# A change to a kernel

A Trainium2 kernel in raw Bass. Each change is traced through the code before it is run; then its result is given, and at the end why.

## The inputs

From the reference program:

~~~python
kernel_name = 'mk_seq_preln_d1_jaxref_r4_4f9719'
~~~

The reference program's inputs, by name, type and shape:

~~~text
L0_attn_x: float32 [8, 512, 256]
L0_attn_Wq: float32 [256, 256]
L0_attn_bq: float32 [256]
L0_attn_Wk: float32 [256, 256]
L0_attn_bk: float32 [256]
L0_attn_Wv: float32 [256, 256]
L0_attn_bv: float32 [256]
L0_attn_Wo: float32 [256, 256]
L0_attn_bo: float32 [256]
L0_ffn_gate_w: float32 [16, 256]
L0_ffn_Wg: float32 [16, 1024, 256]
L0_ffn_Wu: float32 [16, 1024, 256]
L0_ffn_Wd: float32 [16, 256, 1024]
L0_ffn_Sg: float32 [512, 256]
L0_ffn_Su: float32 [512, 256]
L0_ffn_Sd: float32 [256, 512]
~~~

## The kernel

This version passes the check below. Parts that the changes do not touch are left out, as marked.

~~~python
from contextlib import ExitStack
import numpy as np
import concourse.bass as bass
from concourse import mybir
F32 = mybir.dt.float32
F32R = mybir.dt.float32r
BF16 = mybir.dt.bfloat16
I32 = mybir.dt.int32
U32 = mybir.dt.uint32
ALU = mybir.AluOpType
ACT = mybir.ActivationFunctionType
AX = mybir.AxisListType.X
P = 128
B, S, D = 8, 512, 256
T = B * S
NH, DH = 16, 16
WIN = 64
KD = D // P
NT = S // P
E, I, IS = 16, 1024, 512
CAP = T * 2 // E
BITS = 30
PER = BITS // (B - 2)
CT = CAP // P
KI, KS_ = I // P, IS // P
EPS = 1e-5
SCALE = DH ** -0.5
NEG = -1e30
HQ = 4
# ... lines 30 to 39 stand in the diff
    return isinstance(step, int) and step < n
def wait_alone(eng, tally, sem, value):
    eng.wait_ge(sem, value)
    eng.sem_inc(tally[eng.engine], 1)
def build(nc, d):
    with ExitStack() as ctx:
        def sem(name):
# ... lines 47 to 53 stand in the diff
        d["ht"] = scratch("h_t", (B, P, KD, S))
        ident = ctx.enter_context(nc.sbuf_tensor("ident", [P, P], F32))
        bias = ctx.enter_context(nc.sbuf_tensor("bias_qk", [P, 2, KD], F32))
        eps = ctx.enter_context(nc.sbuf_tensor("eps", [P, 1], F32))
# ... lines 58 to 67 stand in the diff
        att.close()
        mlp(nc, d, sem, tally, ident, eps)
def mlp(nc, d, sem, tally, ident, eps):
    TT = T // P
    with ExitStack() as ctx:
        def sb(name, shape, dt=F32):
            return ctx.enter_context(nc.sbuf_tensor(name, shape, dt))
        group = sb("group", [P, TT, E, CT], BF16)
# ... lines 76 to 81 left out
        before = sb("before", [P, P])
        lists = ExpertLists(nc, ctx, sem, pm, group, wparts)
        with ExitStack() as early:
            ht_b = early.enter_context(nc.sbuf_tensor("ht_b", [P, 3, 2, KD, S], F32R))
        weights = ExpertWeights(nc, ctx, sem)
        front(nc, d, sem, tally, ident, eps, group, wparts, pm, probs, seg, cur, blk, before, lists, weights, ht_b)
        weights.place_parts(nc, ctx)
        experts(nc, d, sem, tally, ident, lists, weights)
def project(nc, d, sem, tally, ident, bias, eps, ks, qs, vs, mask, ident16):
    with ExitStack() as ctx:
        def sb(name, shape, dt=F32):
            return ctx.enter_context(nc.sbuf_tensor(name, shape, dt))
        w32 = sb("wqkv", [P, 3, KD, D])
        w_hi = sb("wqkv_hi", [P, 3, KD, D], F32R)
        w_lo = sb("wqkv_lo", [P, 3, KD, D], F32R)
        bv = sb("bv", [P, D])
        x = sb("x", [P, 2, NT, D])
        xn = sb("xn", [P, 2, NT, D])
        stats = sb("stats", [P, NT, 6])
        mv = sb("mv", [P, NT, 2])
        std = sb("std", [P, NT])
# ... lines 103 to 110 stand in the diff
        w_in = sem("p_w_in")
        i_in = sem("p_i_in")
        m_in = sem("p_m_in")
        x_in = [sem("p_x_in0"), sem("p_x_in1")]
        whi = sem("p_whi")
        ready = sem("p_ready")
# ... lines 117 to 121 left out
        xn_s = sem("p_xn")
        tr_s = sem("p_tr")
        thi_s = sem("p_thi")
        tlo_s = sem("p_tlo")
# ... lines 126 to 131 stand in the diff
        with nc.Block() as block:
            @block.sync
            def _(sp):
                sp.dma_start(x[:, 0], d["x"][0]).then_inc(x_in[0], 16)
                sp.dma_start(ident[:], d["ident"]).then_inc(i_in, 16)
                for n, w in enumerate(("Wq", "Wk", "Wv")):
                    sp.dma_start(w32[:, n], d[w]).then_inc(w_in, 16)
                sp.dma_start(bias[:, 0], d["bq"]).then_inc(w_in, 16)
                sp.dma_start(bias[:, 1], d["bk"]).then_inc(w_in, 16)
                sp.dma_start(bv[:], d["bv"]).then_inc(w_in, 16)
                sp.dma_start(x[:, 1], d["x"][1]).then_inc(x_in[1], 16)
                sp.dma_start(m32[:], d["mask"]).then_inc(m_in, 16)
                def step(i, h, more):
                    b = i * 2 + h
# ... lines 146 to 154 stand in the diff
                step(B // 2 - 1, 0, False)
                step(B // 2 - 1, 1, False)
                for h in range(2):
                    sp.wait_ge(out_s[h], 16 * (B // 2))
            @block.gpsimd
            def _(pool):
                pool.memset(eps[:], EPS).then_inc(ready, 1)
# ... lines 162 to 176 stand in the diff
                def std_of(b):
                    act.wait_ge(mv_s, b * NT + NT)
                    act.activation(std[:], mv[:, :, 1], ACT.Sqrt, bias=eps[:, 0:1]).then_inc(std_s, 1)
                def hi_parts(b, h):
                    act.wait_ge(tr_s, b + 1)
                    act.activation(xt_hi[:, h], ps_t[:], ACT.Copy).then_inc(thi_s, 1)
                def qk_hi(b, h, first):
                    for n in range(4):
                        act.wait_ge(qk_s, b * 4 + (n + 1))
# ... lines 186 to 192 stand in the diff
                act.activation(w_hi[:], w32[:], ACT.Copy).then_inc(whi, 1)
                hi_parts(0, 0)
                def step(b, h, first, more):
                    if more:
                        std_of(b + 1)
                    qk_hi(b, h, first)
                    if more:
# ... lines 200 to 202 left out
                with act.Fori(1, B // 2 - 1) as i:
# ... lines 204 to 208 left out
            def _(dve):
                def norm(i, h, b, first):
# ... lines 211 to 213 left out
                    for t in range(NT):
                        wait_alone(dve, tally, stat_s, b * NT + (t + 1))
# ... lines 216 to 219 left out
                    if not first:
                        dve.wait_ge(tr_s, b - 1)
                    for t in range(NT):
                        last = dve.tensor_scalar(xn[:, h, t], x[:, h, t], mv[:, t, 0:1], rstd[:, t:t + 1],
                                                 ALU.subtract, ALU.mult)
                    last.then_inc(xn_s, 1)
                def lo_parts(b, h):
                    dve.wait_ge(thi_s, b + 1)
                    dve.tensor_tensor(xt_lo[:, h], ps_t[:], xt_hi[:, h].bitcast(F32),
                                      ALU.subtract).then_inc(tlo_s, 1)
                def qk_lo(b, h):
# ... lines 231 to 238 stand in the diff
                        dve.wait_ge(v_s, b * 2 + (n + 1))
                        dve.tensor_tensor(vs[:, bass.ds(b * NT + 2 * n, 2), :], ps_v[:, n],
                                          bv[:].unsqueeze(1).to_broadcast([P, 2, D]), ALU.add).then_inc(vev_s, 1)
# ... lines 242 to 259 left out
            def _(pe):
# ... lines 261 to 268 left out
                def q_and_k(b, h, first):
                    pe.wait_ge(tlo_s, b + 1)
                    for n in range(4):
                        w, m = n // 2, n % 2
                        if not first:
                            pe.wait_ge(qlo_s, b * 4 + (n - 3))
# ... lines 275 to 281 left out
                def v(b, h, first):
                    for n in range(2):
# ... lines 284 to 293 left out
                        last.then_inc(v_s, 1)
# ... lines 295 to 297 left out
                def step(b, h, first, more):
                    q_and_k(b, h, first)
                    if more:
                        transposes(b + 1, 1 - h, False)
                    v(b, h, first)
                step(0, 0, True, True)
                step(1, 1, False, True)
                with pe.Fori(1, B // 2 - 1) as i:
                    step(i * 2, 0, False, True)
                    step(i * 2 + 1, 1, False, True)
                step(B - 2, 0, False, True)
                step(B - 1, 1, False, False)
def attend(nc, d, sem, tally, ks, qs, vs, mask, ident16):
# ... lines 311 to 344 stand in the diff
        out_s = [sem("a_out0"), sem("a_out1")]
# ... lines 346 to 602 stand in the diff
    GPS = 3
    sw32 = weights.w32[:, 0:SWC]
    wo32 = weights.w32[:, SWC:SWC + KD * D].rearrange("p (k n) -> p k n", k=KD)
    ga32 = weights.w32[:, SWC + KD * D:SWC + KD * (D + E)].rearrange("p (k n) -> p k n", k=KD)
    DC = NH * S // P
    with ExitStack() as ctx:
        def sb(name, shape, dt=F32):
            return ctx.enter_context(nc.sbuf_tensor(name, shape, dt))
        x1 = sb("x1", [P, T // P, D])
# ... lines 612 to 620 left out
        junk = sb("junk", [P, S], BF16)
# ... lines 622 to 643 left out
        with ExitStack() as late:
            def sl(name, shape):
                return late.enter_context(nc.sbuf_tensor(name, shape, F32))
# ... lines 647 to 653 left out
        ot = sb("ot", [P, 2, KD, S])
# ... lines 655 to 673 left out
        rden_s = sem("o_rden")
        rden_out = sem("o_rden_out")
# ... lines 676 to 702 left out
        y_s = sem("s_y")
        yev_s = sem("s_yev")
        out_s = [sem("s_out0"), sem("s_out1")]
# ... lines 706 to 730 left out
        with nc.Block() as block:
            @block.sync
            def _(sp):
                def load_ot(b):
                    if b >= 2:
                        sp.wait_ge(otlo_s, b - 1)
                    for k in range(KD):
                        for u in range(UB // KD):
                            src = d["ot"][b, k * (UB // KD) + u].rearrange("(h r) q -> h r q", r=32)[:, 0:DH]
# ... lines 740 to 778 left out
                def store(b):
                    sp.wait_ge(yev_s, b * NT + NT)
                    sp.dma_start(d["out"].rearrange("(b t p) n -> b p t n", t=NT, p=P)[b],
                                 x1[:, b * NT:(b + 1) * NT]).then_inc(out_s[b % 2], 16)
# ... lines 783 to 792 left out
            def _(pool):
                def parts(b):
# ... lines 795 to 842 left out
                rest = gl[:].rearrange("p q j e -> p (q j e)")
# ... lines 844 to 1394 left out
class ExpertLists:
    COLS = CT * 5
    PARTS = 4
    SLOTS = 3
    TILES = T // P
    def __init__(self, nc, stack, sem, pm, group, wparts):
        def sb(name, shape, dt=F32):
            return stack.enter_context(nc.sbuf_tensor(name, shape, dt))
# ... lines 1403 to 1452 left out
    def gather(self, pool, tally, rows, e, s, tiles=range(CT)):
# ... lines 1454 to 1457 left out
class ExpertWeights:
    COLS = 3 * KD * I
# ... lines 1460 to 1465 left out
    def place_parts(self, nc, stack):
        self.hi = stack.enter_context(nc.sbuf_tensor("w_hi", [P, 2, self.COLS], F32R))
        self.lo = stack.enter_context(nc.sbuf_tensor("w_lo", [P, 2, self.COLS], F32R))
    def load(self, sp, d, e, n):
        cs = slice(n * KD * I, (n + 1) * KD * I)
        sp.dma_start(self.w32[:, cs], d["We"][e, :, cs]).then_inc(self.in_s[n], 16)
# ... lines 1472 to 1481 left out
def experts(nc, d, sem, tally, ident, lists, weights):
    w_hi, w_lo, wlo_s = weights.hi, weights.lo, weights.lo_s
    with ExitStack() as ctx:
        def sb(name, shape, dt=F32):
            return ctx.enter_context(nc.sbuf_tensor(name, shape, dt))
# ... lines 1487 to 1493 left out
        SLOTS = lists.SLOTS
# ... lines 1495 to 1513 left out
        y_s = sem("e_y")
        ys_s = sem("e_ys")
        sc_s = sem("e_scatter")
        def steps_of(w):
            return -(-(w + 1) * KD * I // weights.STEP)
        with nc.Block() as block:
# ... lines 1520 to 1526 left out
            def _(pool):
                lists.gather(pool, tally, d["hn"], 0, 0, range(CT // 2, CT))
                for e in range(E):
                    for m in range(KI):
                        pool.wait_ge(hhi_s, e * KI + (m + 1))
                        pool.tensor_tensor(h_lo[:, m], h32[:, (e * KI + m) % HB], h_hi[:, m].bitcast(F32),
                                           ALU.subtract).then_inc(hlo_s, 1)
                        if m == LISTED and e + 1 < E:
                            wait_alone(pool, tally, tr_s, e + 1)
                            lists.gather(pool, tally, d["hn"], e + 1, (e + 1) % SLOTS)
                    for c in range(CT):
                        wait_alone(pool, tally, ys_s, e * CT + (c + 1))
                        if c == 0 and e > 0:
                            wait_alone(pool, tally, sc_s, e * (16 * CT))
                        pool.indirect_dma_start(d["out"], bass.IndirectOffsetOnAxis(ap=idx[:, e % SLOTS, c:c + 1], axis=0),
                                                ys[:, e % 2, c], None, compute_op=ALU.add).then_inc(sc_s, 16)
                pool.wait_ge(sc_s, E * 16 * CT)
            @block.scalar
            def _(act):
                def x_hi(e):
                    act.wait_ge(tr_s, e + 1)
                    for k in range(KD):
                        act.activation(xt_hi[:, k], ps_t[:, k], ACT.Copy).then_inc(xhi_s, 1)
# ... lines 1550 to 1552 left out
                for e in range(E):
                    s, more = e % 2, e + 1 < E
                    for m in range(KI):
                        act.wait_ge(gu_s, e * KI + (m + 1))
                        if e > 0 or m >= 2:
                            act.wait_ge(h_s, e * KI + (m - 1))
                        act.activation(ge[:, m % 2], ps_gu[:, m % 2, 0], ACT.Gelu).then_inc(gelu_s, 1)
                        if e > 0 and m == 0:
                            act.wait_ge(y_s, e * CT)
                        if more and m < KI - 1:
                            weights.hi_part(act, e + 1, 1 - s, m)
                        act.wait_ge(h_s, e * KI + (m + 1))
                        act.activation(h_hi[:, m], h32[:, (e * KI + m) % HB], ACT.Copy).then_inc(hhi_s, 1)
# ... lines 1566 to 1568 left out
                    for c in range(CT):
                        act.wait_ge(y_s, e * CT + (c + 1))
                        if c == 0:
                            act.wait_ge(lists.wt_s, e + 1)
                            if e > 1:
                                act.wait_ge(sc_s, (e - 1) * (16 * CT))
                        act.activation(ys[:, s, c], ps_y[:, c % 2, 0:D], ACT.Copy,
                                       scale=wt[:, e % SLOTS, c:c + 1]).then_inc(ys_s, 1)
            @block.vector
            def _(dve):
# ... lines 1579 to 1593 left out
                for e in range(E):
                    s, more = e % 2, e + 1 < E
                    for m in range(KI):
                        dve.wait_ge(gelu_s, e * KI + (m + 1))
                        if e * KI + m >= HB:
                            dve.wait_ge(hlo_s, e * KI + m + 1 - HB)
                        dve.tensor_tensor(h32[:, (e * KI + m) % HB], ge[:, m % 2], ps_gu[:, m % 2, 1], ALU.mult).then_inc(h_s, 1)
                        if m == LISTED and more:
                            if e > 1:
                                dve.wait_ge(sc_s, (e - 1) * (16 * CT))
                                dve.wait_ge(ys_s, (e - 1) * CT)
# ... lines 1605 to 1612 left out
            def _(pe):
                def transposes(e):
                    pe.wait_ge(lists.xg_in, e * (16 * CT) + 16 * CT)
# ... lines 1616 to 1620 left out
                for e in range(E):
                    s, more = e % 2, e + 1 < E
                    pe.wait_ge(wlo_s, e * KI + steps_of(1))
                    pe.wait_ge(xlo_s, e + 1)
                    for m in range(KI):
                        if e > 0 or m >= 2:
                            pe.wait_ge(h_s, e * KI + (m - 1))
# ... lines 1628 to 1634 left out
                        if m == (0 if e else LISTED) and more:
                            lists.product(pe, e + 1, ps_t[:, 0, 0:lists.COLS])
                        if m == MOVED and more:
# ... lines 1638 to 1663 stand in the diff
        return np.ascontiguousarray(w.reshape(-1, P, w.shape[-1]).transpose(1, 0, 2))
    def rows_e(w):
        return np.ascontiguousarray(w.reshape(w.shape[0], -1, P, w.shape[-1]).transpose(0, 2, 1, 3))
    g = {k.split("_", 2)[-1]: np.asarray(v) for k, v in a.items()}
    out = {"x": np.ascontiguousarray(g["x"].reshape(B, NT, P, D).transpose(0, 2, 1, 3))}
    for n in ("Wq", "Wk", "Wv", "Wo"):
        out[n] = rows(g[n])
    for n in ("bq", "bk"):
        out[n] = np.ascontiguousarray(g[n].reshape(KD, P).T)
    for n in ("bv", "bo"):
        out[n] = np.ascontiguousarray(np.broadcast_to(g[n], (P, D)))
# ... lines 1675 to 1704 left out
~~~

## The check

Each version is built for the chip and then run in the instruction-level simulator with its race detector on. The run must end, and the outputs must be finite and agree with the reference within bounds. A version can fail by a data race, a semaphore race, a deadlock, NaN or inf, wrong values, a read of memory that it has not written, or a refusal by the build. The simulator fills memory that was never written with NaN and refuses most reads of bytes that still belong to an earlier tile.

## Change 1, to the kernel above

~~~diff
--- before.py
+++ after.py
@@ -30,10 +30,17 @@
 UB = NH // HQ
 NU = B * UB
 VW = 32
-M_ROW = 96
+M_ROW = 48
+RING = 3
+ZC = P + 1
+ZS = NT * ZC
 LO = [0] + [P * i - WIN for i in range(1, NT)]
 HI = [S] + [min(P * i + P + WIN, S) for i in range(1, NT)]
 W = [h - l for l, h in zip(LO, HI)]
+WZ = [w + 2 for w in W]
+SIDE = ZC + 1
+FAR = [0, WIN + SIDE, WIN, WIN]
+UPPER = [0, SIDE, SIDE, ZC]
 def three(h_l, h_r, l_l, l_r):
     return ((h_l, h_r), (h_l, l_r), (l_l, h_r))
 def is_peeled(step, n):
@@ -47,7 +54,7 @@
             return ctx.enter_context(nc.semaphore(name))
         def scratch(name, shape):
             return nc.dram_tensor(name, shape, F32).ap()
-        d["qk"] = scratch("qk_parts", (B, 4, D, S))
+        d["qk"] = scratch("qk_parts", (B, 4, D, ZS))
         d["ot"] = scratch("attn_t", (B, UB, P, S))
         d["rden"] = scratch("rden", (B, NH, S))
         d["hn"] = scratch("h_rows", (T, D))
@@ -58,10 +65,10 @@
         tally = {nc.vector.engine: sem("tally_dve"), nc.gpsimd.engine: sem("tally_pool"),
                  nc.sync.engine: sem("tally_sp")}
         att = ctx.enter_context(ExitStack())
-        ks = att.enter_context(nc.sbuf_tensor("ks", [P, UB, HQ, S], F32R))
-        qs = att.enter_context(nc.sbuf_tensor("qs", [P, UB, HQ, S], F32R))
+        ks = att.enter_context(nc.sbuf_tensor("ks", [P, UB, HQ // 2, ZS], F32R))
+        qs = att.enter_context(nc.sbuf_tensor("qs", [P, UB, HQ // 2, ZS], F32R))
         v = att.enter_context(nc.sbuf_tensor("v", [P, B * NT, D], F32))
-        mask = att.enter_context(nc.sbuf_tensor("mask16", [P, S + 2 * P], BF16))
+        mask = att.enter_context(nc.sbuf_tensor("mask16", [P, S + WZ[1]], BF16))
         ident16 = att.enter_context(nc.sbuf_tensor("ident16", [P, P], BF16))
         project(nc, d, sem, tally, ident, bias, eps, ks, qs, v, mask, ident16)
         attend(nc, d, sem, tally, ks, qs, v, mask, ident16)
@@ -103,8 +110,8 @@
         rstd = sb("rstd", [P, NT])
         xt_hi = sb("xt_hi", [P, 2, KD, S], F32R)
         xt_lo = sb("xt_lo", [P, 2, KD, S], F32R)
-        qk = sb("qk", [P, 2, 4, KD, S], F32R)
-        m32 = sb("mask32", [P, S + 2 * P])
+        qk = sb("qk", [P, 2, 4, KD, NT, ZC], F32R)
+        m32 = sb("mask32", [P, S + WZ[1]])
         ps_t = ctx.enter_context(nc.psum_tensor("ps_t", [P, KD, S], F32))
         ps_qk = ctx.enter_context(nc.psum_tensor("ps_qk", [P, 4, S], F32))
         ps_v = ctx.enter_context(nc.psum_tensor("ps_v", [P, 2, 2, D], F32))
@@ -126,6 +133,7 @@
         qk_s = sem("p_qk")
         qhi_s = sem("p_qhi")
         qlo_s = sem("p_qlo")
+        z_s = sem("p_z")
         v_s = sem("p_v")
         vev_s = sem("p_vev")
         out_s = [sem("p_out0"), sem("p_out1")]
@@ -146,9 +154,9 @@
                     if more:
                         sp.wait_ge(xn_s, b + 1)
                         sp.dma_start(x[:, h], d["x"][b + 2]).then_inc(x_in[h], 16)
-                    sp.wait_ge(qlo_s, b * 4 + 4)
+                    sp.wait_ge(z_s, b + 1)
                     sp.dma_start(d["qk"][b].rearrange("c (m p) q -> p c m q", p=P),
-                                 qk[:, h].bitcast(F32)).then_inc(out_s[h], 16)
+                                 qk[:, h].rearrange("p c m k i -> p c m (k i)").bitcast(F32)).then_inc(out_s[h], 16)
                 with sp.Fori(0, B // 2 - 1) as i:
                     step(i, 0, True)
                     step(i, 1, True)
@@ -162,15 +170,17 @@
                 pool.wait_ge(ready, 1)
                 pool.memset(qs[:].bitcast(F32), 0.0).then_inc(ready, 1)
                 pool.wait_ge(ready, 2)
-                pool.memset(ks[:].bitcast(F32), 0.0).then_inc(ready, 1)
+                pool.memset(ks[:].bitcast(F32), 1.0).then_inc(ready, 1)
                 pool.wait_ge(ready, 3)
-                pool.memset(ks[M_ROW:M_ROW + 2].bitcast(F32), 1.0).then_inc(ready, 1)
-                pool.wait_ge(ready, 4)
                 pool.wait_ge(m_in, 16)
                 pool.tensor_copy(mask[:], m32[:]).then_inc(ready, 1)
                 pool.wait_ge(i_in, 16)
                 pool.tensor_copy(ident16[:], ident[:]).then_inc(ready, 1)
-                pool.wait_ge(ready, 6)
+                pool.wait_ge(ready, 5)
+                for b in range(B):
+                    pool.wait_ge(qlo_s, b * 4 + 4)
+                    rows = qk[:, b % 2].rearrange("p c m k i -> p (c m) k i")
+                    pool.tensor_copy(rows[:, :, :, P], rows[:, :, 0, 0:1].to_broadcast([P, 4 * KD, NT])).then_inc(z_s, 1)
             @block.scalar
             def _(act):
                 act.wait_ge(ready, 1)
@@ -186,7 +196,7 @@
                         if n == 0 and not first:
                             act.wait_ge(out_s[h], b * 8 - 8 * h)
                         w, m = n // 2, n % 2
-                        act.activation(qk[:, h, 2 * w, m], ps_qk[:, n], ACT.Identity,
+                        act.activation(qk[:, h, 2 * w, m, :, 0:P], ps_qk[:, n].rearrange("p (k i) -> p k i", i=P), ACT.Identity,
                                        bias=bias[:, w, m:m + 1]).then_inc(qhi_s, 1)
                 std_of(0)
                 act.wait_ge(w_in, 16 * 6)
@@ -231,8 +241,8 @@
                     for n in range(4):
                         w, m = n // 2, n % 2
                         dve.wait_ge(qhi_s, b * 4 + (n + 1))
-                        dve.scalar_tensor_tensor(out=qk[:, h, 2 * w + 1, m], in0=ps_qk[:, n],
-                                                 scalar=bias[:, w, m:m + 1], in1=qk[:, h, 2 * w, m].bitcast(F32),
+                        dve.scalar_tensor_tensor(out=qk[:, h, 2 * w + 1, m, :, 0:P], in0=ps_qk[:, n].rearrange("p (k i) -> p k i", i=P),
+                                                 scalar=bias[:, w, m:m + 1], in1=qk[:, h, 2 * w, m, :, 0:P].bitcast(F32),
                                                  op0=ALU.add, op1=ALU.subtract).then_inc(qlo_s, 1)
                 def v_out(b):
                     for n in range(2):
@@ -311,34 +321,28 @@
     with ExitStack() as ctx:
         def sb(name, shape, dt=F32):
             return ctx.enter_context(nc.sbuf_tensor(name, shape, dt))
-        SL = UB
         vx = sb("vx", [P, 2, NT, HQ * VW])
-        mx = sb("mx", [P, 2, HQ, NT])
-        far = sb("far", [1, HQ])
-        nm = sb("nm", [P, 2, HQ * NT], F32R)
+        mx = sb("mx", [P, 2, 2, 2, NT])
+        nm = sb("nm", [P, 2, 2, 2 * NT], F32R)
         mt = sb("mt", [P, 2, 32])
-        pt = [sb(f"pt{i}", [P, 2, HQ, W[i]]) for i in range(NT)]
-        pq = sb("pq", [P, 2, HQ, NT - 1])
+        junk = sb("junk_s", [P, RING, S], BF16)
+        pt = [sb(f"pt{i}", [P, 2, HQ, S if i == 0 else 2 * SIDE]) for i in range(NT)]
         on = sb("on", [P, 2, S])
         DC = NH * S // P
         den = sb("den", [P, DC])
-        ps_s = ctx.enter_context(nc.psum_tensor("ps_s", [P, 2, 2 * S], F32))
-        ps_p = ctx.enter_context(nc.psum_tensor("ps_p", [P, 2, S], F32))
-        ps_x = ctx.enter_context(nc.psum_tensor("ps_x", [P, 2, HQ, NT - 1, 2], F32))
-        key0, query0 = ps_x[:, 0], ps_x[:, 1]
+        ps_s = ctx.enter_context(nc.psum_tensor("ps_s", [P, RING, S], F32))
+        ps_p = ctx.enter_context(nc.psum_tensor("ps_p", [P, 2, 2, S], F32))
         ps_o = ctx.enter_context(nc.psum_tensor("ps_o", [P, S], F32))
-        qk_in = [sem(f"a_qk_in{s}") for s in range(SL)]
+        qk_in = [sem(f"a_qk_in{s}") for s in range(UB)]
         ones_s = sem("a_ones")
         v_s = sem("a_v")
-        m_in = [sem(f"a_m_in{s}") for s in range(SL)]
+        m_in = [sem(f"a_m_in{s}") for s in range(UB)]
         sc_s = sem("a_sc")
         mx_s = sem("a_mx")
-        mk_s = sem("a_mk")
         neg_s = sem("a_neg")
         mt_s = sem("a_mt")
         st_s = sem("a_st")
         exp_s = sem("a_exp")
-        q0_s = sem("a_q0")
         av_s = sem("a_av")
         sel_s = sem("a_sel")
         nrm_s = sem("a_nrm")
@@ -346,257 +350,233 @@
         den_in = sem("a_den_in")
         rden_s = sem("a_rden")
         rden_out = sem("a_rden_out")
-        GROUPS = [(0, h, 2) for h in range(0, HQ, 2)] + [(j, 0, HQ) for j in range(1, NT)]
-        TJOBS = [(0, h, 1) for h in range(HQ)] + [(i, h, 2) for i in range(1, NT) for h in range(0, HQ, 2)]
-        GJ, SJ = len(GROUPS), len(TJOBS)
-        EOF = [sum(j[0] < i for j in TJOBS) for i in range(NT + 1)]
+        SCORES = [(j, h) for j in range(NT) for h in range(HQ)]
+        TJOBS = [(i, p) for i in range(NT) for p in range(HQ // 2)]
+        SG, SJ = len(SCORES), len(TJOBS)
         N0 = P + WIN
         MK = P // 32
-        def after(b, t, n):
-            return b + (t + n) // UB, (t + n) % UB
+        LOADS, MROWS = 12, 2 * MK + 4
+        def whole(tile):
+            return tile.rearrange("p (k c) -> p k c", c=ZC)[:, :, 0:P]
+        def window(tile, n):
+            return tile[:, ZC * n - WIN - 1:ZC * n - WIN - 1 + WZ[n]]
+        def tile_of(tile, n):
+            return tile[:, ZC * n:ZC * n + P]
         with nc.Block() as block:
             @block.gpsimd
             def _(pool):
-                def window(b, t, i):
-                    wait_alone(pool, tally, exp_s, b * (UB * SJ) + (t * SJ + EOF[i + 1]))
-                    for lo, hi, sign in ((0, P, 1), (P, W[i], -1)):
-                        part = pt[i][:, t % 2, :, lo:hi]
-                        last = pool.affine_select(out=part, in_=part, pattern=[[0, HQ], [sign, hi - lo]],
-                                                  compare_op=ALU.is_ge, fill=0.0, base=0, channel_multiplier=-sign)
+                def near_only(u, i):
+                    pool.wait_ge(exp_s, u * SJ + 2 * (i + 1))
+                    for n in range(W[i] // WIN):
+                        first, sign = (n * (WIN + 1), 1) if n < 2 else (UPPER[i] + (n - 2) * (WIN + 1), -1)
+                        part = pt[i][:, u % 2, :, first:first + WIN]
+                        last = pool.affine_select(out=part, in_=part, pattern=[[0, HQ], [sign, WIN]], compare_op=ALU.is_ge,
+                                                  fill=0.0, base=sign * (n % 2) * WIN, channel_multiplier=-sign)
                     last.then_inc(sel_s, 1)
-                def take_v(b, t, fresh):
-                    if not fresh:
-                        wait_alone(pool, tally, av_s, b * UB + (t - 1))
-                    src = vs[:, bass.ds(b * NT, NT), t * HQ * DH:(t + 1) * HQ * DH].rearrange("p n (h c) -> p n h c", c=DH)
-                    dst = vx[:, t % 2].rearrange("p n (h c) -> p n h c", c=VW)[:, :, :, 0:DH]
+                def take_v(u):
+                    b, t = u // UB, u % UB
+                    if u >= 2:
+                        pool.wait_ge(av_s, u - 1)
+                    src = vs[:, b * NT:(b + 1) * NT, t * HQ * DH:(t + 1) * HQ * DH].rearrange("p n (h c) -> p n h c", c=DH)
+                    dst = vx[:, u % 2].rearrange("p n (h c) -> p n h c", c=VW)[:, :, :, 0:DH]
                     pool.tensor_copy(dst, src).then_inc(v_s, 1)
                 pool.memset(vx[:], 1.0).then_inc(ones_s, 1)
                 pool.wait_ge(ones_s, 1)
-                for t in range(UB):
-                    take_v(0, t, t < 2)
+                for u in range(NU):
+                    take_v(u)
                     for i in range(1, NT):
-                        window(0, t, i)
-                with pool.Fori(1, B) as b:
-                    for t in range(UB):
-                        take_v(b, t, False)
-                        for i in range(1, NT):
-                            window(b, t, i)
+                        near_only(u, i)
             @block.sync
             def _(sp):
-                def load(b, t):
-                    def heads(part):
-                        return d["qk"][b, part, t * HQ * DH:(t + 1) * HQ * DH, :].rearrange("(h c) q -> c h q", c=DH)
-                    for row, part, dst in QK_ROWS:
-                        sp.dma_start(dst[row:row + DH, t].bitcast(F32), heads(part)).then_inc(qk_in[t], 16)
-                QK_ROWS = [(DH * r, part, dst) for dst, parts in ((qs, (0, 0, 1)), (ks, (2, 3, 2)))
-                           for r, part in enumerate(parts)]
-                def m_rows(b, t):
-                    sp.wait_ge(mt_s, b * UB + (t + 1))
-                    for k in range(MK):
-                        dst = qs[M_ROW:M_ROW + 2, t].rearrange("c h (j k i) -> c (h j) k i", j=NT, i=32)[:, :, k]
-                        sp.dma_start(dst.bitcast(F32), mt[32 * k:32 * k + 32, t % 2]).then_inc(m_in[t], 16)
-                def store(b, t):
-                    wait_alone(sp, tally, nrm_s, b * UB + (t + 1))
-                    sp.dma_start(d["ot"][b, t], on[:, t % 2]).then_inc(out_s[t % 2], 16)
+                def load(u):
+                    b, t = u // UB, u % UB
+                    for dst, parts in ((qs, (0, 0, 1)), (ks, (2, 3, 2))):
+                        for n, part in enumerate(parts):
+                            heads = d["qk"][b, part, t * HQ * DH:(t + 1) * HQ * DH, :].rearrange(
+                                "(p r c) q -> r c p q", r=2, c=DH)
+                            for r in range(2):
+                                row = 64 * r + DH * n
+                                sp.dma_start(dst[row:row + DH, t].bitcast(F32), heads[r]).then_inc(qk_in[t], 16)
+                def m_rows(u):
+                    t = u % UB
+                    sp.wait_ge(mt_s, u + 1)
+                    for r in range(2):
+                        rows = qs[64 * r + M_ROW:64 * r + M_ROW + 2, t].bitcast(F32)
+                        for k in range(MK):
+                            dst = rows.rearrange("c p (j i) -> c (p j) i", j=NT)[:, :, 32 * k:32 * k + 32]
+                            sp.dma_start(dst, mt[32 * k + 16 * r:32 * k + 16 * r + 16, u % 2]).then_inc(m_in[t], 16)
+                        for z in (1, 2):
+                            sp.dma_start(rows[:, :, ZC * z + P:ZC * (z + 1)], mt[16 * r:16 * r + 16:NT, u % 2, 0:1],
+                                         allow_slow_non_contiguous=True).then_inc(m_in[t], 16)
+                def store(u):
+                    sp.wait_ge(nrm_s, u + 1)
+                    sp.dma_start(d["ot"][u // UB, u % UB], on[:, u % 2]).then_inc(out_s[u % 2], 16)
                 def load_den(b):
-                    wait_alone(sp, tally, out_s[1], b * (16 * UB // 2) + 16 * UB // 2)
+                    for s in range(2):
+                        sp.wait_ge(out_s[s], 16 * (UB // 2) * (b + 1))
                     src = d["ot"][b].rearrange("t (h r) (c i) -> t h r c i", r=32, i=DC)[:, :, DH]
                     sp.dma_start(den[:], src).then_inc(den_in, 16)
                 def store_rden(b):
-                    wait_alone(sp, tally, rden_s, b + 1)
+                    sp.wait_ge(rden_s, b + 1)
                     sp.dma_start(d["rden"][b].rearrange("h (c i) -> (h c) i", i=DC), den[:]).then_inc(rden_out, 16)
-                    wait_alone(sp, tally, rden_out, b * 16 + 16)
-                for t in range(UB):
-                    load(0, t)
-                m_rows(0, 0)
-                def body(b, t, load_next, first=False, peeled=False):
-                    if load_next or t < UB - 1:
-                        m_rows(*after(b, t, 1))
-                    if load_next:
-                        sp.wait_ge(st_s, b * (UB * SJ) + (t + 1) * SJ)
-                        load(b + 1, t)
-                    if not first:
-                        store(*after(b, t, -1))
-                    if t == 1 and not peeled:
+                    sp.wait_ge(rden_out, b * 16 + 16)
+                for u in range(UB):
+                    load(u)
+                m_rows(0)
+                for u in range(NU):
+                    b, t = u // UB, u % UB
+                    if u + 1 < NU:
+                        m_rows(u + 1)
+                    if u + UB < NU:
+                        sp.wait_ge(st_s, (u + 1) * SJ)
+                        load(u + UB)
+                    if u >= 1:
+                        store(u - 1)
+                    if b >= 1 and t == 1:
                         load_den(b - 1)
-                    if t == 3 and not peeled:
+                    if b >= 1 and t == 3:
                         store_rden(b - 1)
-                for t in range(UB):
-                    body(0, t, True, t == 0, True)
-                with sp.Fori(1, B - 1) as b:
-                    for t in range(UB):
-                        body(b, t, True)
-                for t in range(UB):
-                    body(B - 1, t, False)
-                store(B - 1, UB - 1)
+                store(NU - 1)
                 for h in range(2):
                     sp.wait_ge(out_s[h], 16 * NU // 2)
             @block.vector
             def _(dve):
-                def maxima(b, t, fresh):
-                    mxu = mx[:, t % 2]
-                    for g, (j, h, n) in enumerate(GROUPS):
-                        dve.wait_ge(sc_s, b * (UB * GJ) + (t * GJ + g + 1))
-                        if g == 0 and not fresh:
-                            dve.wait_ge(neg_s, b * (2 * UB) + (2 * t - 2))
-                        tile = ps_s[:, (t * GJ + g) % 2].rearrange("p (h q) -> p h q", h=n)
-                        last = dve.tensor_reduce(mxu[:, h:h + n, j], tile[:, :, 0:N0 if j == 0 else W[j]], AX, ALU.max)
-                        if j == 0:
-                            last = dve.tensor_reduce(far[:, h:h + n], tile[0:1, :, N0:S], AX, ALU.max)
-                        last.then_inc(mx_s, 1)
-                    dve.wait_ge(mx_s, b * (UB * GJ) + (t + 1) * GJ)
-                    dve.tensor_tensor(mxu[:, :, 1:NT], mxu[:, :, 1:NT], key0[:, :, :, 0], ALU.max).then_inc(mk_s, 1)
-                    dve.tensor_tensor(mxu[0:1, :, 0], mxu[0:1, :, 0], far[:], ALU.max).then_inc(mk_s, 1)
-                    dve.wait_ge(mk_s, b * (2 * UB) + (2 * t + 2))
-                    m = mxu.rearrange("p h j -> p (h j)")
-                    dve.tensor_scalar(nm[:, 0], m, -1.0, None, ALU.mult).then_inc(neg_s, 1)
-                    dve.wait_ge(neg_s, b * (2 * UB) + (2 * t + 1))
-                    dve.scalar_tensor_tensor(out=nm[:, 1], in0=m, scalar=-1.0, in1=nm[:, 0].bitcast(F32),
+                def maxima(u):
+                    if u >= 2:
+                        dve.wait_ge(neg_s, 2 * (u - 1))
+                    for g, (j, h) in enumerate(SCORES):
+                        dve.wait_ge(sc_s, u * SG + g + 1)
+                        n, m = (S, mask[:, 0:S]) if j == 0 else (WZ[j], mask[:, S:S + WZ[j]])
+                        dve.tensor_tensor_reduce(junk[:, (u * SG + g) % RING, 0:n], ps_s[:, (u * SG + g) % RING, 0:n], m, 1.0, -3e38, ALU.add, ALU.max,
+                                                 mx[:, u % 2, h % 2, h // 2, j:j + 1]).then_inc(mx_s, 1)
+                    dve.wait_ge(mx_s, (u + 1) * SG)
+                    m = mx[:, u % 2].rearrange("p r h j -> p r (h j)")
+                    dve.tensor_scalar(nm[:, :, 0], m, -1.0, None, ALU.mult).then_inc(neg_s, 1)
+                    dve.wait_ge(neg_s, 2 * u + 1)
+                    dve.scalar_tensor_tensor(out=nm[:, :, 1], in0=m, scalar=-1.0, in1=nm[:, :, 0].bitcast(F32),
                                              op0=ALU.mult, op1=ALU.subtract).then_inc(neg_s, 1)
-                    dve.wait_ge(neg_s, b * (2 * UB) + (2 * t + 2))
-                    if not fresh:
-                        pb, pt_ = after(b, t, -2)
-                        dve.wait_ge(m_in[pt_], (pb + 1) * 16 * MK)
-                    dve.transpose(mt[:, t % 2], nm[:].rearrange("p c m -> p (c m)").bitcast(F32)).then_inc(mt_s, 1)
+                    dve.wait_ge(neg_s, 2 * u + 2)
+                    if u >= 2:
+                        dve.wait_ge(m_in[(u - 2) % UB], ((u - 2) // UB + 1) * 16 * MROWS)
+                    dve.transpose(mt[:, u % 2], nm[:].rearrange("p r c m -> p (r c m)").bitcast(F32)).then_inc(mt_s, 1)
                 def reciprocals(b):
                     dve.wait_ge(den_in, b * 16 + 16)
                     dve.reciprocal(den[:], den[:]).then_inc(rden_s, 1)
-                for t in range(UB):
-                    maxima(0, t, t < 2)
-                maxima(1, 0, False)
-                with dve.Fori(1, B - 1) as b:
-                    for t in range(UB):
-                        maxima(*after(b, t, 1), False)
-                        if t == 3:
-                            reciprocals(b - 1)
-                for t in range(1, UB):
-                    maxima(B - 1, t, False)
+                for u in range(NU):
+                    maxima(u)
+                    if u >= 9 and u % UB == 1:
+                        reciprocals((u - 9) // UB)
                 reciprocals(B - 2)
             @block.scalar
             def _(act):
-                def out_rows(b, t, fresh):
-                    act.wait_ge(av_s, b * UB + (t + 1))
-                    if not fresh:
-                        act.wait_ge(out_s[t % 2], b * (16 * UB // 2) + 16 * (t // 2))
-                    act.activation(on[:, t % 2], ps_o[:], ACT.Copy).then_inc(nrm_s, 1)
-                def query0_exps(b, t, more):
-                    act.wait_ge(st_s, b * (UB * SJ) + (t + 1) * SJ)
-                    if more:
-                        act.wait_ge(mk_s, b * (2 * UB) + 2 * (t + 3))
-                    act.activation(pq[:, t % 2], query0[:, :, :, 0], ACT.Exp, scale=SCALE).then_inc(q0_s, 1)
-                def body(b, t, fresh, late, fresh_out=False, more=True, begun=True):
-                    for n, (i, h, nh) in enumerate(TJOBS):
-                        act.wait_ge(st_s, b * (UB * SJ) + (t * SJ + n + 1))
-                        if n == 0 and not fresh:
-                            act.wait_ge(av_s, b * UB + (t - 1))
-                        act.activation(pt[i][:, t % 2, h:h + nh],
-                                       ps_p[:, n % 2].rearrange("p (h q) -> p h q", h=nh)[:, :, 0:W[i]],
-                                       ACT.Exp, scale=SCALE).then_inc(exp_s, 1)
-                        if n == 1 and late:
-                            ob, ot = after(b, t, -2)
-                            out_rows(ob, ot, fresh_out)
-                        if n == 1 and begun:
-                            query0_exps(*after(b, t, -1), more)
-                for t in range(UB):
-                    body(0, t, t < 2, t >= 2, True, True, t > 0)
-                with act.Fori(1, B - 1) as b:
-                    for t in range(UB):
-                        body(b, t, False, True)
-                for t in range(UB):
-                    body(B - 1, t, False, True, False, t < UB - 1)
-                query0_exps(B - 1, UB - 1, False)
-                out_rows(B - 1, UB - 2, False)
-                out_rows(B - 1, UB - 1, False)
+                def out_rows(u):
+                    act.wait_ge(av_s, u + 1)
+                    if u >= 2:
+                        act.wait_ge(out_s[u % 2], 16 * (u // 2))
+                    act.activation(on[:, u % 2], ps_o[:], ACT.Copy).then_inc(nrm_s, 1)
+                for u in range(NU):
+                    for n, (i, p) in enumerate(TJOBS):
+                        act.wait_ge(st_s, u * SJ + n + 1)
+                        if n == 0 and u >= 2:
+                            act.wait_ge(av_s, u - 1)
+                        dst, src = pt[i][:, u % 2, 2 * p:2 * p + 2], ps_p[:, n % 2]
+                        if i in (1, 2):
+                            dst = dst.rearrange("p r (s c) -> p r s c", s=2)[:, :, :, 0:ZC]
+                            src = src[:, :, 0:2 * ZC].rearrange("p r (s c) -> p r s c", s=2)
+                        elif i == NT - 1:
+                            dst, src = dst[:, :, 0:WZ[i]], src[:, :, 0:WZ[i]]
+                        act.activation(dst, src, ACT.Exp, scale=SCALE).then_inc(exp_s, 1)
+                        if n == 0 and u >= 2:
+                            out_rows(u - 2)
+                out_rows(NU - 2)
+                out_rows(NU - 1)
             @block.tensor
             def _(pe):
-                def score_job(b, t, g, free):
-                    j, h0, nh = GROUPS[g]
+                def score(u, g):
+                    b, t = u // UB, u % UB
+                    j, h = SCORES[g]
+                    n = u * SG + g
                     if g == 0:
-                        pe.wait_ge(qk_in[t], b * 96 + 96)
-                    if free:
-                        pe.wait_ge(mx_s, b * (UB * GJ) + (t * GJ + g - 1))
-                    for c in range(nh):
-                        h = h0 + c
-                        q = qs[0:M_ROW, t, h, j * P:(j + 1) * P]
-                        m_off = 0 if j == 0 else S
-                        tile = ps_s[:, (t * GJ + g) % 2].rearrange("p (h q) -> p h q", h=nh)[:, c]
-                        masked = N0 if j == 0 else W[j]
-                        pe.matmul(tile[:, 0:masked], ident16[:], mask[:, m_off:m_off + masked], start=True, stop=False,
-                                  skip_group_check=True)
-                        last = pe.matmul(tile[:, 0:W[j]], q, ks[0:M_ROW, t, h, LO[j]:HI[j]], start=False, stop=True,
-                                         skip_group_check=True)
-                        if j > 0:
-                            last = pe.matmul(key0[:, h, j - 1], q, ks[0:M_ROW, t, h, 0:2], start=True, stop=True,
-                                             skip_group_check=True)
-                    last.then_inc(sc_s, 1)
-                def st_job(b, t, n, free):
-                    i, h0, nh = TJOBS[n]
+                        pe.wait_ge(qk_in[t], (b + 1) * 16 * LOADS)
+                    if n >= RING:
+                        pe.wait_ge(mx_s, n + 1 - RING)
+                    rows = slice(64 * (h % 2), 64 * (h % 2) + M_ROW)
+                    q = tile_of(qs[rows, t, h // 2], j)
+                    k = ks[rows, t, h // 2]
+                    k = whole(k) if j == 0 else window(k, j)
+                    out = ps_s[:, n % RING]
+                    out = out.rearrange("p (k c) -> p k c", c=P) if j == 0 else out[:, 0:WZ[j]]
+                    pe.matmul(out, q, k, start=True, stop=True).then_inc(sc_s, 1)
+                def exponents(u, n):
+                    b, t = u // UB, u % UB
+                    i, p = TJOBS[n]
                     if n == 0:
-                        pe.wait_ge(m_in[t], (b + 1) * 16 * MK)
-                    if free:
-                        pe.wait_ge(exp_s, b * (UB * SJ) + (t * SJ + n - 1))
-                    for c in range(nh):
-                        h = h0 + c
-                        k = ks[:, t, h, i * P:(i + 1) * P]
-                        out = ps_p[:, n % 2].rearrange("p (h q) -> p h q", h=nh)[:, c]
+                        pe.wait_ge(m_in[t], (b + 1) * 16 * MROWS)
+                    if u * SJ + n >= 2:
+                        pe.wait_ge(exp_s, u * SJ + n - 1)
+                    if i == 0:
+                        for r in range(2):
+                            pe.matmul(ps_p[:, n % 2, r, 0:N0], ident16[:], mask[:, 0:N0], start=True, stop=False,
+                                      skip_group_check=True)
+                    for r in range(2):
+                        rows = slice(64 * r, 64 * r + 64)
+                        k = tile_of(ks[rows, t, p], i)
+                        q, out = qs[rows, t, p], ps_p[:, n % 2, r]
                         if i == 0:
-                            pe.matmul(out[:, 0:N0], ident16[:], mask[:, 0:N0], start=True, stop=False, skip_group_check=True)
-                            last = pe.matmul(out, k, qs[:, t, h], start=False, stop=True, skip_group_check=True)
+                            last = pe.matmul(out.rearrange("p (k c) -> p k c", c=P), k, whole(q), start=False,
+                                             stop=True, skip_group_check=True)
                         else:
-                            pe.matmul(out[:, 0:W[i]], k, qs[:, t, h, LO[i]:HI[i]], start=True, stop=True,
-                                      skip_group_check=True)
-                            last = pe.matmul(query0[:, h, i - 1], k, qs[:, t, h, 0:2], start=True, stop=True,
-                                             skip_group_check=True)
+                            last = pe.matmul(out[:, 0:WZ[i]], k, window(q, i), start=True, stop=True)
                     last.then_inc(st_s, 1)
-                def times_v(b, t, i, first):
+                def near(rows, v, p, i):
+                    out = ps_o[rows, LO[i]:HI[i]]
+                    if i < NT - 1:
+                        pe.matmul(out.rearrange("p (k c) -> p k c", c=WIN), v,
+                                  p.rearrange("p (k c) -> p k c", c=WIN + 1)[:, :, 0:WIN],
+                                  start=False, stop=True, skip_group_check=True)
+                    else:
+                        pe.matmul(out[:, 0:WIN], v, p[:, 0:WIN], start=False, stop=True, skip_group_check=True)
+                        pe.matmul(out[:, WIN:W[i]], v, p[:, WIN + 1:W[i] + 1], start=False, stop=True, skip_group_check=True)
+                def times_v(u, i):
+                    s = u % 2
                     if i == 0:
-                        pe.wait_ge(exp_s, b * (UB * SJ) + (t + 1) * SJ)
-                        pe.wait_ge(v_s, b * UB + (t + 1))
-                        if not first:
-                            pe.wait_ge(nrm_s, b * UB + t)
+                        pe.wait_ge(exp_s, (u + 1) * SJ)
+                        pe.wait_ge(v_s, u + 1)
+                        if u >= 1:
+                            pe.wait_ge(nrm_s, u)
                     else:
-                        pe.wait_ge(sel_s, b * (UB * (NT - 1)) + (t * (NT - 1) + i))
-                        if i == 1:
-                            pe.wait_ge(q0_s, b * UB + (t + 1))
-                    n = N0 if i == 0 else W[i]
+                        pe.wait_ge(sel_s, u * (NT - 1) + i)
                     for h in range(HQ):
-                        last = pe.matmul(ps_o[32 * h:32 * h + 32, LO[i]:LO[i] + n], vx[:, t % 2, i, h * VW:(h + 1) * VW],
-                                         pt[i][:, t % 2, h, 0:n], start=i == 0, stop=True, skip_group_check=True)
+                        rows, v = slice(32 * h, 32 * h + 32), vx[:, s, i, h * VW:(h + 1) * VW]
+                        if i == 0:
+                            pe.matmul(ps_o[rows, 0:N0], v, pt[0][:, s, h, 0:N0], start=True, stop=True, skip_group_check=True)
+                        else:
+                            near(rows, v, pt[i][:, s, h], i)
                     for h in range(HQ):
-                        rows = slice(32 * h, 32 * h + 32)
-                        v = vx[:, t % 2, i, h * VW:(h + 1) * VW]
+                        rows, v = slice(32 * h, 32 * h + 32), vx[:, s, i, h * VW:(h + 1) * VW]
                         if i == 0:
-                            last = pe.matmul(ps_o[rows, N0:S], v[0:1], pt[0][0:1, t % 2, h, N0:S], start=False, stop=True,
+                            last = pe.matmul(ps_o[rows, N0:S], v[0:1], pt[0][0:1, s, h, N0:S], start=False, stop=True,
                                              skip_group_check=True)
                         else:
-                            last = pe.matmul(ps_o[rows, 0:1], v, pq[:, t % 2, h, i - 1:i], start=False, stop=True,
+                            z = FAR[i]
+                            last = pe.matmul(ps_o[rows, 0:1], v, pt[i][:, s, h, z:z + 1], start=False, stop=True,
                                              skip_group_check=True)
                     if i == NT - 1:
                         last.then_inc(av_s, 1)
-                def body(b, t, more, first=False, second=False):
-                    for g in range(GJ):
-                        if g == 2 and not first:
-                            pe.wait_ge(q0_s, b * UB + t)
-                        if more and g < GJ - 1:
-                            score_job(*after(b, t, 2), g, True)
-                        for n in (2 * g, 2 * g + 1):
-                            st_job(b, t, n, not first or n > 1)
-                        if more and g == GJ - 1:
-                            score_job(*after(b, t, 2), g, True)
-                        if g > 0 and not first:
-                            times_v(*after(b, t, -1), g - 1, second)
-                for t in range(2):
-                    for g in range(GJ):
-                        score_job(0, t, g, t > 0 or g > 1)
-                for t in range(UB):
-                    body(0, t, True, t == 0, t == 1)
-                with pe.Fori(1, B - 1) as b:
-                    for t in range(UB):
-                        body(b, t, True)
-                for t in range(UB):
-                    body(B - 1, t, t < UB - 2)
+                for u in range(2):
+                    for g in range(SG):
+                        score(u, g)
+                AV = {3: 0, 5: 1, 6: 2, 7: 3}
+                for u in range(NU):
+                    for n in range(SJ):
+                        if u + 2 < NU:
+                            score(u + 2, 2 * n)
+                            score(u + 2, 2 * n + 1)
+                        exponents(u, n)
+                        if u >= 1 and n in AV:
+                            times_v(u - 1, AV[n])
                 for i in range(NT):
-                    times_v(B - 1, UB - 1, i, False)
+                    times_v(NU - 1, i)
 def front(nc, d, sem, tally, ident, eps, group, wparts, pm, probs, seg_probs, cur, blk, before, lists, weights, ht_b):
     SWC = 2 * KD * IS + KS_ * D
     HC = 7
@@ -1638,26 +1618,35 @@
                             pe.wait_ge(lists.lst_s, e + 2)
                             transposes(e + 1)
                     pe.wait_ge(wlo_s, e * KI + KI)
-                    for t in range(CT):
-                        if e > 0 or t >= 2:
-                            pe.wait_ge(ys_s, e * CT + (t - 1))
+                    def contract(t, ks):
                         ts = slice(t * P, (t + 1) * P)
-                        c = 0
-                        for k in range(KI):
+                        for k in ks:
                             if t == 0:
                                 pe.wait_ge(hlo_s, e * KI + (k + 1))
+                            c = 3 * k
                             for l, r in three(h_hi[:, k, ts], down(w_hi, s, k), h_lo[:, k, ts], down(w_lo, s, k)):
                                 last = pe.matmul(ps_y[:, t % 2, 0:D], l, r, start=c == 0, stop=c == 3 * KI - 1)
                                 c += 1
-                        last.then_inc(y_s, 1)
+                        return last
+                    if e > 0:
+                        pe.wait_ge(ys_s, e * CT)
+                    contract(0, range(KI - 1))
+                    contract(1, range(KI - 1))
+                    contract(0, range(KI - 1, KI)).then_inc(y_s, 1)
+                    contract(1, range(KI - 1, KI)).then_inc(y_s, 1)
+                    for t in range(2, CT):
+                        pe.wait_ge(ys_s, e * CT + (t - 1))
+                        contract(t, range(KI)).then_inc(y_s, 1)
 _OUT = ((B, S, D), "float32")
 def _mask():
     p = np.arange(P)[:, None]
     c = np.arange(S)[None]
     near = np.abs(p - c) <= WIN
     first = np.where(near | (p == 0) | (c == 0), 0.0, NEG)
-    c = np.arange(2 * P)[None]
-    rest = np.where((c >= p) & (c <= p + 2 * WIN), 0.0, NEG)
+    z = np.arange(WZ[1])[None]
+    far = z % ZC == WIN
+    c = z - (z > WIN) - (z > WIN + ZC)
+    rest = np.where(far | ((c >= p) & (c <= p + 2 * WIN)), 0.0, NEG)
     return np.concatenate([first, rest], 1).astype(np.float32)
 def _layouts(a):
     def rows(w):
~~~

### Trace

1. Hunks in order.
 - Constants: `M_ROW` 48, `RING` 3, `ZC` 129, `ZS` 516, `WZ` = [514, 258, 258, 194], `SIDE` 130, `FAR` = [0, 194, 64, 64], `UPPER` = [0, 130, 130, 129].
 - `build`: `d["qk"]` gets `ZS` columns; `ks`, `qs` become [P,4,2,516]; `mask` shrinks or grows with `WZ[1]`.
 - `project`: `qk` gains a 129th column per tile, `z_s`, a Pool copy, and one memset fewer.
 - `attend`: rewritten and fully unrolled; `ps_s` 3 banks, `ps_p` 4, `ps_o` 1; new `junk`, `mx`, `nm`, `pt`; `ps_x`, `pq`, `far`, `mk_s`, `q0_s` go.
 - `experts`: `contract` interleaves t=0 and t=1. `_mask`: new window part.

2. Space. `ks` and `qs` take 4*2*516*4 = 16512 B each against 32768. `qk` grows by 256 B, the `pt` tiles by 2432 B, `junk` costs 3072 B. The total falls. PSUM is 3+4+1 = 8 banks, exactly full.

3. `ready` counting: eps 1, qs 2, ks 3, mask 4, ident16 5, and `pool.wait_ge(ready, 5)` fits. The visible ACT wait is 1. Waits in the omitted lines cannot be read.

4. Does the z column get its data in time? Pool waits `qlo_s` b*4+4; each DVE increment follows `qhi_s`, so hi and lo are both written. The copy has shape [P,8,4] from [P,8,1] broadcast. For b=2, does it overwrite a buffer DMA still reads? ACT waited `out_s[h]` >= b*8-8*h = 16 before its first write, and Pool is behind ACT through DVE. b=3, h=1: 24-8 = 16. SP waits `z_s` b+1 before the store, so all four z columns are written before they are sent. This closes for the Fori trips too.

5. Loads: per unit 2 destinations x 3 parts x 2 = 12 DMAs, `LOADS` = 12. `heads[r]` is [16,2,516] with head 2p+r, the same as `dst[row:row+16, t]`. Rows 0..47 and 64..111 are filled; the part pairs give hi·hi, hi·lo, lo·hi. Reload of slot t waits `st_s` (u+1)*8, after all scores and exponents of u.

6. Window geometry. n=1: start 64, 258 columns: 64..127, z 128, tile 129..256, z 257, 258..321. n=3: start 322, 194 columns, ending at 515, the last legal one. `_mask`: `z % ZC == WIN` hits 64 and 193, the two z positions. The near condition uses c with both removed. It agrees with the layout.

7. The m rows. Are the transposed partitions in the order the DMA takes? `nm` flattens as r*16 + c*8 + (h*4+j); `mt[32k+16r : +16]` therefore gives (c, p j), against a destination [2,8,32]. Partition is in dim 0 of the printed source. z: `mt[16r:16r+16:4, u%2, 0:1]` is (c, p) with j=0 and query 0, written to columns 257 and 386. The count is 2*(4+2) = 12 = `MROWS`. How the builder splits a source of 4 partitions against [2,2,1] is not printed; the Trainium skill's DMA page warns against later dims that step partitions, but the printed pattern has none.

8. Columns 128 and 515 keep m = 0 from the `qs` memset. Are they read as weights? `FAR[1]` = 194 is window column 193, layout column 257. `FAR[2]` = 64 is 257; `FAR[3]` = 64 is 386. So the unshifted exponentials are written to `pt` but never multiplied. Overflow there would need a scaled score near 88, unlikely after layer norm.

9. Rows 50..63 in `exponents`: `ks` holds 1.0 and `qs` 0.0, so they add nothing. Rows 48 and 49 add -m hi and lo. `score` uses 48 rows only, starting at 0 or 64, which are legal row starts.

10. `pt` for i=1: halves of 129 at offsets 0 and 130. `near` splits 260 as 4x65 and takes 64 each: 0..63, 65..128, 130..193, 195..258. That skips z (64, 194) and the unwritten 129 and 259. For i=3, 0..63 and 65..192. `near_only`: n=3 of i=1 starts at 195 with base -64, sign -1: p-x-64 >= 0, i.e. c <= p+128. n=2 of i=3 starts at 129. No unwritten byte is read.

11. `ps_s` ring: score n waits `mx_s` n-2, so reductions up to n-3 are done, the last user of that bank. `junk` slot n%3 is rewritten only after `sc_s` n+1, whose score waited for that same reduction, so this overwrite is ordered too. `tensor_tensor_reduce` has one PSUM input, one SBUF input and an fp32 result in `mx`; bf16 receives only the discarded elementwise output.

12. `ps_p`: r=0 and r=1 lie in different banks, so the two row tiles never share one. For i=0, ident with `start=True` clears the bank's bits and writes 0:192; the key matmul adds there and overwrites 192:512, the PSUM rule in the Trainium skill. The next use waits `exp_s` u*8+n-1. `ps_o`: i=0 writes every column first, then `near` adds from 64 up and `FAR` adds to column 0.

13. Other buffers. `pt` and `vx` rewrite after `av_s` u-1. `mx` waits `neg_s` 2(u-1). `mt` waits all 12 DMAs of u-2. `on` waits `out_s` 16*(u//2), so each output semaphore has one store in flight; `load_den(0)` at u=5 waits 32 on `out_s[0]`, with store(4) already issued, but ACT waited 32 before writing `on` for unit 4, so store(2) is complete.

14. Deadlock? SP at u=7: `m_rows(8)`, `load(11)`, `store(6)`, `store_rden(0)`. `store(6)` needs `out_rows(6)` in ACT's unit 8, behind exponents(8,0), whose m rows were just issued; score(10,0) there needs load(10), from u=6. `store_rden(0)` needs DVE's reciprocal after maxima(9): scores(9) run with exponents(7), load(9) came at u=5, and `den_in` comes at u=5. At the end `reciprocals(5)` follows u=29 and `reciprocals(6)` follows all; `load_den(6)` is at u=29, `store_rden(6)` at 31. First trip: scores 0 and 1 run ahead on loads 0 and 1. No cycle.

15. `experts`: CT = 4. c restarts at 3k, so start falls on k=0 and stop on 23. t=1 uses k 0..6 after t=0 waited those `hlo_s`; k=7 likewise. e>0 waits `ys_s` e*4, covering both slots; t=2 waits e*4+1. Is an open group cleared by the other's start? That needs both slots of `ps_y` in one bank. Its declaration is left out; the `0:D` slice suggests a wider, bank-sized slot, and ACT already reads one slot while PE fills the other.

16. No fault was found. The riskiest new access is the z column of `qs` with its own m; it closes on `for z in (1, 2)` against `FAR`, with `MROWS` counting both. Residual doubt sits in builder rules for strided and odd-offset operands and in the unseen `ps_y` shape. The forecast is a pass.

Verdict before the run: it passes the check (chance of passing: 82 in 100).

### Result

The version passed the check. It also gave the right result on a Trainium2 chip.

## Why change 1 passed

A near version was refused by the build:

~~~text
AssertionError: matmul: the stationary operand (lhsT) lowers to [[4160, 48], [65, 2], [1, 64]], which must be a [K, M] pattern with exactly one free dimension (got 3 dims including the partition dim); slice or rearrange lhsT so its free dims merge (the compiler back end: "RHS AP can only have one free dimension")
  line 73, in build: attend(nc, d, sem, tally, ks, qs, v, mask, ident16)
  line 486, in attend: @block.tensor
  line 553, in _: score(u, g)
  line 502, in score: pe.matmul(out, q, k, start=True, stop=True).then_inc(sc_s, 1)
~~~

From that version to this one (the hunks that bear on the fault; 11 others are left out):

~~~diff
--- before.py
+++ after.py
@@ -33,12 +33,13 @@
 M_ROW = 48
 RING = 3
-ZC = WIN + 1
-ZS = S // WIN * ZC
+ZC = P + 1
+ZS = NT * ZC
 LO = [0] + [P * i - WIN for i in range(1, NT)]
 HI = [S] + [min(P * i + P + WIN, S) for i in range(1, NT)]
 W = [h - l for l, h in zip(LO, HI)]
-BLOCKS = [w // WIN for w in W]
-WZ = [b * ZC - (b * ZC) % 2 for b in BLOCKS]
-FAR = [0, 2 * ZC + WIN, WIN, WIN]
+WZ = [w + 2 for w in W]
+SIDE = ZC + 1
+FAR = [0, WIN + SIDE, WIN, WIN]
+UPPER = [0, SIDE, SIDE, ZC]
 def three(h_l, h_r, l_l, l_r):
     return ((h_l, h_r), (h_l, l_r), (l_l, h_r))
@@ -356,8 +357,10 @@
         MK = P // 32
         LOADS, MROWS = 12, 2 * MK + 4
-        def blocks(tile, first, n):
-            return tile.rearrange("p (k c) -> p k c", c=ZC)[:, first:first + n, 0:WIN]
+        def whole(tile):
+            return tile.rearrange("p (k c) -> p k c", c=ZC)[:, :, 0:P]
         def window(tile, n):
-            return tile[:, ZC * (2 * n - 1):ZC * (2 * n - 1) + WZ[n]]
+            return tile[:, ZC * n - WIN - 1:ZC * n - WIN - 1 + WZ[n]]
+        def tile_of(tile, n):
+            return tile[:, ZC * n:ZC * n + P]
         with nc.Block() as block:
             @block.gpsimd
@@ -495,9 +502,9 @@
                         pe.wait_ge(mx_s, n + 1 - RING)
                     rows = slice(64 * (h % 2), 64 * (h % 2) + M_ROW)
-                    q = blocks(qs[rows, t, h // 2], 2 * j, 2)
+                    q = tile_of(qs[rows, t, h // 2], j)
                     k = ks[rows, t, h // 2]
-                    k = blocks(k, 0, S // WIN) if j == 0 else window(k, j)
+                    k = whole(k) if j == 0 else window(k, j)
                     out = ps_s[:, n % RING]
-                    out = out.rearrange("p (k c) -> p k c", c=WIN) if j == 0 else out[:, 0:WZ[j]]
+                    out = out.rearrange("p (k c) -> p k c", c=P) if j == 0 else out[:, 0:WZ[j]]
                     pe.matmul(out, q, k, start=True, stop=True).then_inc(sc_s, 1)
                 def exponents(u, n):
@@ -514,12 +521,21 @@
                     for r in range(2):
                         rows = slice(64 * r, 64 * r + 64)
-                        k = blocks(ks[rows, t, p], 2 * i, 2)
+                        k = tile_of(ks[rows, t, p], i)
                         q, out = qs[rows, t, p], ps_p[:, n % 2, r]
                         if i == 0:
-                            last = pe.matmul(out.rearrange("p (k c) -> p k c", c=WIN), k, blocks(q, 0, S // WIN), start=False,
+                            last = pe.matmul(out.rearrange("p (k c) -> p k c", c=P), k, whole(q), start=False,
                                              stop=True, skip_group_check=True)
                         else:
                             last = pe.matmul(out[:, 0:WZ[i]], k, window(q, i), start=True, stop=True)
                     last.then_inc(st_s, 1)
+                def near(rows, v, p, i):
+                    out = ps_o[rows, LO[i]:HI[i]]
+                    if i < NT - 1:
+                        pe.matmul(out.rearrange("p (k c) -> p k c", c=WIN), v,
+                                  p.rearrange("p (k c) -> p k c", c=WIN + 1)[:, :, 0:WIN],
+                                  start=False, stop=True, skip_group_check=True)
+                    else:
+                        pe.matmul(out[:, 0:WIN], v, p[:, 0:WIN], start=False, stop=True, skip_group_check=True)
+                        pe.matmul(out[:, WIN:W[i]], v, p[:, WIN + 1:W[i] + 1], start=False, stop=True, skip_group_check=True)
                 def times_v(u, i):
                     s = u % 2
~~~

In a matmul without `perf_mode=DoubleRow`, the build takes a stationary operand only if it lowers to [K, M] with one free dimension. That rule comes from the near version's message.

The near version used 65-column blocks (`ZC = WIN + 1`), so a 128-query tile spanned two blocks, each ending in a spare column. `blocks(qs[rows, t, h // 2], 2 * j, 2)` lowered to [[4160, 48], [65, 2], [1, 64]]: a partition step of 4·2·520 = 4160, and two free dimensions that cannot merge because 65 is not 64. The matmul in `score` was refused. `exponents` built its `k` the same way and would likely have been refused next (not run).

Here `ZC = P + 1` puts the spare column after each whole tile. `tile[:, ZC * n:ZC * n + P]` is 128 contiguous columns: with partition step 4·2·516 = 4128, q becomes [[4128, 48], [1, 128]], recomputed from the shapes. `exponents` takes `k` through `tile_of` too. The split forms remain only on moving operands and outputs, such as `whole(k)`, `whole(q)` and the reshaped `out`, and the build accepted those.

The trace in hindsight. The recounts hold: 12 loads, `MROWS` 2·(4+2) = 12, `pt` growth 76·32 = 2432 B, `UPPER`/`FAR` offsets, CT = 4.

No step tested the free dimensions of lhsT. Of the operands' layout, step 9 checked only the rows ("legal row starts"), and step 16 left builder rules for strided operands as doubt, so the place where the near version broke was not closed.

Step 15 rested on the left-out `ps_y` declaration ("suggests a wider, bank-sized slot"); step 8's "unlikely" was a guess about scores; step 3 left hidden waits open. The pass settles these for the tested inputs, along with step 7's four-partition DMA and the strided operands. The correct chip result was measured separately.

To carry over. When a change pads or interleaves the columns of a matmul operand, write out the stationary operand's lowered pattern and check that its free part merges into one dimension; a padded view that the build accepts as moving operand can be refused as lhsT.
